# A change to a kernel

A Trainium2 kernel in raw Bass. Each change is traced through the code before it is run; then its result is given, and at the end why.

## The inputs

From the reference program:

~~~python
kernel_name = 'mk_conv_seq_d4_conv_nchw128_e1eb27'
~~~

The reference program's inputs, by name, type and shape:

~~~text
x: float32 [4, 128, 64, 64]
L0_conv_q_w: float32 [128, 128]
L0_conv_q_b: float32 [128]
L0_conv_v_w: float32 [128, 128]
L0_conv_v_b: float32 [128]
L0_conv_lw1_w: float32 [32, 128]
L0_conv_lw1_b: float32 [32]
L0_conv_lw2_w: float32 [1, 32]
L0_conv_lw2_b: float32 [1]
L0_conv_bw1_w: float32 [32, 128]
L0_conv_bw1_b: float32 [32]
L0_conv_bw2_w: float32 [1, 32]
L0_conv_bw2_b: float32 [1]
L0_conv_lin_w: float32 [128, 128, 3, 3]
L0_conv_lin_b: float32 [128]
L1_conv_W_in: float32 [128, 256]
L1_conv_K_conv: float32 [128, 1, 3, 3]
L1_conv_b_conv: float32 [128]
L1_conv_gamma: float32 [128]
L1_conv_beta: float32 [128]
L1_conv_W_dt: float32 [128, 136]
L1_conv_b_dt: float32 [136]
L1_conv_W_dtr: float32 [8, 128]
L1_conv_b_dtr: float32 [128]
L1_conv_A_log: float32 [128, 64]
L1_conv_D_param: float32 [128]
L1_conv_W_out: float32 [128, 128]
L2_conv_Wf: float32 [1, 128]
L2_conv_bf: float32 [1]
L2_conv_Wg: float32 [1, 128]
L2_conv_bg: float32 [1]
L2_conv_Wh: float32 [128, 128]
L2_conv_bh: float32 [128]
L3_conv_Win: float32 [512, 128]
L3_conv_conv_w: float32 [256, 1, 4]
L3_conv_conv_b: float32 [256]
L3_conv_Wx: float32 [40, 256]
L3_conv_Wdt: float32 [256, 8]
L3_conv_bdt: float32 [256]
L3_conv_A_log: float32 [256, 16]
L3_conv_D: float32 [256]
L3_conv_Wout: float32 [128, 256]
L3_conv_gn_w: float32 [128]
L3_conv_gn_b: float32 [128]
~~~

## The kernel

This version passes the check below. Parts that the changes do not touch are left out, as marked.

~~~python
from contextlib import ExitStack
import itertools
import numpy as _np
import concourse.bass as bass
from concourse import mybir
F32 = mybir.dt.float32
BF16 = mybir.dt.bfloat16
ALU = mybir.AluOpType
ACT = mybir.ActivationFunctionType
AX = mybir.AxisListType
B, C, H, W = 4, 128, 64, 64
N = H * W
T = N // 128
BANK = 512
NB = N // BANK
ds = bass.ds
def columns(widths):
    at, out = 0, {}
# ... lines 19 to 26 left out
def sparse_attention_layer(nc, x, w, weights_in, first_in, rest_in):
    CH = 1024
    NC = N // CH
# ... lines 30 to 38 left out
    with ctx:
        sb = lambda name, shape, dt=F32: ctx.enter_context(nc.sbuf_tensor("l0_" + name, shape, dt))
        sem = lambda name: ctx.enter_context(nc.semaphore("l0_" + name))
        wt = lambda name: w[:, L0_AT[name]]
# ... lines 43 to 67 left out
        ps = ctx.enter_context(nc.psum_tensor("l0_ps", [128, 8, BANK], F32))
# ... lines 69 to 93 left out
        def _(pe):
# ... lines 95 to 100 left out
            with pe.Fori(0, B) as b:
# ... lines 102 to 113 left out
                for j in range(NB // 2):
                    pe.wait_ge(v_out, b * NB + j + 1)
                    for p in range(2):
                        at = (2 * j + p) * BANK
# ... lines 118 to 127 left out
                for t in range(T):
                    p, at = t // 4 % 2, t // 8 * BANK + t % 4 * 128
# ... lines 130 to 147 left out
                def step(new, old, older, h):
# ... lines 149 to 158 left out
                    def transpose(g):
# ... lines 160 to 162 left out
                        for j in range(4):
                            at = (4 * g + j) * 128
# ... lines 165 to 194 left out
                for j in range(NB):
                    for tap in range(9):
                        dy, dx = tap // 3, tap % 3
                        at = L0_AT["lin_w"].start + tap * C
# ... lines 199 to 269 left out
        def _(dve):
# ... lines 271 to 278 left out
            with dve.Fori(0, B) as b:
# ... lines 280 to 282 left out
                for j in range(NB):
                    dve.wait_ge(v_mm, b * NB + j + 1)
                    nc.vector.tensor_tensor(vT[:, j * BANK:(j + 1) * BANK].rearrange("p (a c) -> p a c", a=4),
                                            ps[:, j, :].rearrange("p (a c) -> p a c", a=4),
                                            wt("v_b").unsqueeze(1).broadcast_to([128, 4, 128]),
                                            ALU.add).then_inc(v_out, 1)
# ... lines 289 to 368 left out
                for j in range(NB):
# ... lines 370 to 374 left out
                    nc.vector.tensor_tensor(part, part, lin[:, j % 2, :], ALU.add).then_inc(residual_done, 1)
# ... lines 376 to 378 left out
S1 = 64
R1 = 8
PARTS = 3
SEL = 32
DT_AT = PARTS * SEL
TURNED = (1, 2, 3, 5, 7, 8, 9, 11, 15, 18, 25, 26, 29, 31)
MADE = (0, 1, 3, 5, 8, 9, 13, 14, 15, 18, 19, 21, 29, 31)
FIRST_TURNED = min([(k, 0) for k in TURNED] + [(k, 1) for k in range(S1 // 2) if k not in MADE])
# ... lines 387 to 393 stand in the diff
    NC = N // CH
    NCH = B * NC
    PAIRS = S1 // 2
# ... lines 397 to 400 left out
    with ctx:
        sb = lambda name, shape, dt=F32: ctx.enter_context(nc.sbuf_tensor("l1_" + name, shape, dt))
        sem = lambda name: ctx.enter_context(nc.semaphore("l1_" + name))
        wt = lambda name: w[:, L1_AT[name]]
        ident = wt("ident")
        half = lambda j: slice(j * BANK, (j + 1) * BANK)
        taps = sb("taps", [128, 9, C])
# ... lines 408 to 415 left out
        du = sb("du", [128, 2, CH])
        duT = sb("duT", [128, 2, BLK, 128])
# ... lines 418 to 424 stand in the diff
        z3, rows_sb = usq, z1[0:S1, :]
        part = z2[0:PARTS * SEL, 0:CH // 2].bitcast(BF16)
# ... lines 427 to 432 left out
        conv_raw = xt[:].rearrange("p s n -> p (s n)")[:, 0:10 * C]
        ps = ctx.enter_context(nc.psum_tensor("l1_ps", [128, 8, BANK], F32))
        flat = lambda a: ps[:, a:a + 2, :].rearrange("p a b -> p (a b)")
        even_in, odd_in, y_sum = flat(0), flat(2), flat(4)
# ... lines 437 to 449 left out
        conv_mm = sem("conv_mm"); silu_out = sem("silu_out"); g_out = sem("g_out")
        b_mm = sem("b_mm"); inp_done = sem("inp_done"); xt_ready = sem("xt_ready"); xt_mm = sem("xt_mm")
        xt_made = sem("xt_made")
# ... lines 453 to 459 stand in the diff
                engine.wait_ge(signal, count)
        def window(unit):
            K, q = divmod(unit, S1)
            n = q // HS if K % 2 else 2 * USES - 1 - q // HS
            first = 4 * (n // 2) + n % 2 + (1 if K % 2 else 2)
            return slice(first, first + CH)
# ... lines 466 to 468 left out
        def along(K):
            return slice(None, None, -1) if K % 2 else slice(None)
        def turned_before(P):
            return P // PAIRS * len(TURNED) + sum(k < P % PAIRS for k in TURNED)
# ... lines 473 to 506 left out
        def _(pe):
# ... lines 508 to 537 left out
            def prep_c(K, p, j):
# ... lines 539 to 542 left out
                nc.tensor.matmul(prep_ps[0:S1, :], wt("c_w"), u[:, p, half(j)], start=True, stop=True).then_inc(bc_mm, 1)
# ... lines 544 to 570 left out
            def convolution(K, j, n):
                if n == 0:
                    at_least(pe, g_out, 2 * K + j)
                b, c = divmod(K, NC)
# ... lines 575 to 579 left out
                c0, c1 = max(0, -dx), min(W, W - dx)
                ins = nc.tensor.matmul(out[:, r0 - first:r1 - first, c0:c1], taps[:, 3 * (dy + 1) + dx + 1, :],
# ... lines 582 to 587 stand in the diff
                    pe.wait_ge(residual_done, 2 * K + 1)
                elif K + 2 < NCH:
# ... lines 590 to 594 left out
                nc.tensor.matmul(prep_ps, wt("out_w"), yg[:, half(j)], start=True, stop=True).then_inc(out_mm, 1)
# ... lines 596 to 604 left out
            def turn_back(P, odd):
                n = halves_before(P, odd)
                at_least(pe, scan_done, 2 * P + odd - 1)
                by_pool = odd and P % PAIRS in MADE
# ... lines 609 to 616 left out
                    ins.then_inc(xt_mm, 1)
            def add_pair(P, phase):
# ... lines 619 to 625 stand in the diff
                    pe.wait_ge(first_half_mm, P + 1)
                lower, upper = slice(0, 64), slice(64, 128)
                for own, other, j in ((lower, upper, phase), (upper, lower, 1 - phase)):
                    for odd, to in enumerate((own, other)):
                        ins = nc.tensor.matmul(ps[to, 4 + j, :], ident[own, own], hc[own, (2 * P + odd) % CS, half(j)],
                                               start=k == 0 and phase == 0, stop=k == PAIRS - 1 and phase == 1)
                if phase == 1:
                    ins.then_inc(sum_mm, 2)
# ... lines 634 to 654 left out
            for K in range(NCH):
                p = K % 2
                for k in range(PAIRS):
# ... lines 658 to 661 left out
                    if K + 1 < NCH:
# ... lines 663 to 675 left out
                            prep_delta(K + 1, k - 16)
                        if k in (25, 27):
# ... lines 678 to 683 stand in the diff
                        turn_back(P + 1, 0)
                    elif P + 1 < NCH * PAIRS:
# ... lines 686 to 692 left out
                project(NCH - 1, j)
        @block.scalar
# ... lines 695 to 702 stand in the diff
                nc.scalar.activation(root[:], var[:], ACT.Ln)
                act.drain()
                nc.scalar.activation(root[:], root[:], ACT.Exp, scale=-0.5).then_inc(root_ready, 1)
            def add_beta(K, p, j):
                act.wait_ge(u_scaled, 2 * K + j + 1)
                part_u = u[:, p, half(j)]
                nc.scalar.activation(part_u, part_u, ACT.Identity, bias=wt("beta")).then_inc(u_ready, 1)
            def bdt_copy(K, j):
# ... lines 711 to 714 left out
                nc.scalar.activation(rest[:, half(j)], prep_ps[0:DT_AT + R1, :], ACT.Identity,
# ... lines 716 to 731 left out
            def delta_copy(K, p, j):
# ... lines 733 to 736 left out
                nc.scalar.activation(delta[:, p, half(j)], prep_ps, ACT.Relu,
                                     bias=wt("dtr_b")).then_inc(delta_out, 1)
# ... lines 739 to 752 left out
            def silu(K, j):
# ... lines 754 to 756 left out
                nc.scalar.activation(cg[:, half(j)], conv_ps, ACT.Silu, bias=wt("conv_b")).then_inc(silu_out, 1)
                nc.scalar.preload_act_table_set("natural_log_exp_and_others")
            def decays(unit, p):
# ... lines 760 to 765 left out
                nc.scalar.activation(decay[:, unit % DS, :], crossed[:] if q % 2 else delta[:, p, :], ACT.Exp,
                                     scale=wt("A")[:, q:q + 1]).then_inc(decay_ready, 1)
            def turned_input(P, odd, p):
# ... lines 769 to 773 left out
                at = k if odd else SEL + TURNED.index(k)
# ... lines 775 to 785 left out
            nc.scalar.activation(wt("A"), wt("A"), ACT.Exp).then_inc(A_ready, 1)
# ... lines 787 to 850 left out
        def _(pool):
# ... lines 852 to 872 left out
            def soft_max(K, p):
                pool.wait_ge(exp_ln, 3 * K + 3)
                nc.gpsimd.tensor_tensor(delta[:, p, :], delta[:, p, :], z2[:], ALU.add).then_inc(low_ready, 1)
# ... lines 876 to 878 left out
            def soft_sum(K, p):
                pool.wait_ge(low_ready, 2 * K + 2)
                nc.gpsimd.tensor_tensor(delta[:, p, :], delta[:, p, :], z3[:], ALU.add).then_inc(delta_ready, 1)
            def input_rate(K, p):
# ... lines 883 to 892 stand in the diff
                pool.wait_ge(c_in[unit % CS], 16 * (unit // CS) + 16)
                nc.gpsimd.tensor_tensor(hc[:, unit % CS, :], h[:, unit % HS, window(unit)][:, along(K)], hc[:, unit % CS, :],
                                        ALU.mult).then_inc(hc_done, 1)
            def odd_input(P, p):
                K, k = divmod(P, PAIRS)
                if k == MADE[0]:
# ... lines 899 to 914 left out
            if 0 in MADE:
                odd_input(0, 0)
            for K in range(NCH):
                p = K % 2
                for k in range(PAIRS):
                    P = K * PAIRS + k
                    if P + 1 < NCH * PAIRS and (k + 1) % PAIRS in MADE:
                        odd_input(P + 1, p if k + 1 < PAIRS else 1 - p)
                    if K + 1 < NCH and k == 7:
# ... lines 924 to 931 stand in the diff
                        if k == 14:
                            split_rest(K + 1)
# ... lines 934 to 939 left out
                        if k == 22:
# ... lines 941 to 947 stand in the diff
                dve.wait_ge(var_mm, K + 1)
                nc.vector.tensor_scalar(var[:], prep_ps[:, 0:BLK], 1.0 / C, 1e-5, ALU.mult, ALU.add).then_inc(var_rstd, 1)
            def scale_u(K, p, j):
                dve.wait_ge(rstd_mm, 2 * K + j + 1)
                part_u = u[:, p, half(j)]
                nc.vector.scalar_tensor_tensor(out=part_u, in0=part_u, scalar=wt("gamma"), in1=prep_ps, op0=ALU.mult,
                                               op1=ALU.mult).then_inc(u_scaled, 1)
            def bt_copy(K, p):
                dve.wait_ge(bt_mm, K + 1)
                nc.vector.tensor_tensor(BT[:, p, :, :], prep_ps[:, 0:BLK * BTW].rearrange("p (t n) -> p t n", t=BLK),
                                        wt("bt_b").unsqueeze(1).broadcast_to([128, BLK, BTW]),
                                        ALU.add).then_inc(bt_ready, 1)
            def gate_conv(K, j):
                dve.wait_ge(silu_out, 2 * K + j + 1)
# ... lines 962 to 972 stand in the diff
                nc.vector.tensor_tensor(own, own, prep_ps, ALU.add).then_inc(residual_done, 1)
# ... lines 974 to 978 left out
            def scan(P, odd):
                unit = 2 * P + odd
                K, q = divmod(unit, S1)
                if odd or P % PAIRS in TURNED:
# ... lines 983 to 987 left out
                at = last_column(unit - S1) if K % NC else 0
                before = h[:, unit % HS, at:at + 1] if K % NC else zero[:]
                nc.vector.tensor_tensor_scan(h[:, unit % HS, window(unit)][:, along(K)], decay[:, unit % DS, :],
                                             odd_in if odd else even_in, before, ALU.mult, ALU.add).then_inc(scan_done, 1)
# ... lines 992 to 999 left out
            nc.vector.tensor_scalar(wt("A"), wt("A"), -1.0, None, ALU.mult).then_inc(setup, 1)
# ... lines 1001 to 1004 left out
            nc.vector.tensor_tensor(taps[:], conv_raw[:, C:].rearrange("p (t c) -> p t c", c=C),
                                    conv_raw[:, 0:C].unsqueeze(1).broadcast_to([128, 9, C]), ALU.mult).then_inc(taps_ready, 1)
            bt_copy(0, 0)
            even_input(0, 0)
            for K in range(NCH):
                p = K % 2
                for k in range(PAIRS):
                    P = K * PAIRS + k
# ... lines 1013 to 1022 stand in the diff
                    if k in (21, 22) and K:
                        residual(K - 1, k - 21)
                    if K + 1 < NCH:
                        if k == 5:
                            rstds(K + 1)
                        if k in (8, 9):
# ... lines 1029 to 1036 stand in the diff
L2_AT, L2_WIDTH = columns(L2_WEIGHTS)
def rank_one_attention_layer(nc, x, w, weights_in, x_dram):
    BANK_ORDER = [*range(1, NB), 0]
    ctx = ExitStack()
    with ctx:
        sb = lambda name, shape, dt=F32: ctx.enter_context(nc.sbuf_tensor("l2_" + name, shape, dt))
        sem = lambda name: ctx.enter_context(nc.semaphore("l2_" + name))
        wt = lambda name: w[:, L2_AT[name]]
# ... lines 1045 to 1048 left out
        hs = sb("hs", [128, 2, C])
# ... lines 1050 to 1058 left out
        ps = ctx.enter_context(nc.psum_tensor("l2_ps", [128, 8, BANK], F32))
        xb_ready = sem("xb_ready"); bank_free = sem("bank_free")
        g_mm = sem("g_mm"); g_out = sem("g_out"); f_mm = sem("f_mm"); f_out = sem("f_out")
        h_mm = sem("h_mm"); h_out = sem("h_out"); max_ready = sem("max_ready")
        exp_ready = sem("exp_ready"); hs_ready = sem("hs_ready"); tile_mm = sem("tile_mm"); sum_mm = sem("sum_mm")
# ... lines 1064 to 1066 left out
        def _(sp):
            for b in range(B):
                for j in range(0, NB, 2):
                    sp.wait_ge(bank_free, NB + b * NB + j + 2)
                    at = slice(b * N + j * BANK, b * N + (j + 2) * BANK)
                    sp.dma_start(x_dram[:, at], x[:, at]).then_inc(x_stored, 16)
            sp.wait_ge(x_stored, 16 * B * NB // 2)
        @block.tensor
        def _(pe):
            pe.sem_inc(tile_mm, 2)
            pe.wait_ge(weights_in, 16)
            with pe.Fori(0, B) as b:
# ... lines 1079 to 1089 left out
                for n, j in enumerate(BANK_ORDER):
                    pe.wait_ge(g_out, b * NB + n + 1)
# ... lines 1092 to 1097 left out
                def tile(t, s, start=False, stop=False):
                    pe.wait_ge(hs_ready, b * T + t + 1)
                    for j in range(NB):
                        ins = nc.tensor.matmul(ps[:, j, :], hs[:, s, :], E[:, s, j * BANK:(j + 1) * BANK], start=start,
                                               stop=stop)
                        if stop:
                            ins.then_inc(sum_mm, 1)
# ... lines 1105 to 1111 left out
                pe.wait_ge(sum_mm, b * NB + NB)
                pe.sem_inc(tile_mm, 1)
        @block.scalar
        def _(act):
            act.wait_ge(weights_in, 16)
            with act.Fori(0, B) as b:
                for n, j in enumerate(BANK_ORDER):
                    act.wait_ge(g_mm, b * NB + n + 1)
                    nc.scalar.activation(g[:, j * BANK:(j + 1) * BANK], ps[:, j, :], ACT.Identity,
                                         bias=wt("g_b")).then_inc(g_out, 1)
# ... lines 1122 to 1129 left out
        def _(dve):
            dve.sem_inc(bank_free, NB)
            dve.wait_ge(weights_in, 16)
            with dve.Fori(0, B) as b:
                nc.vector.tensor_copy(xb[:], x[:, ds(b * N, N)]).then_inc(xb_ready, 1)
                for n, j in enumerate(BANK_ORDER):
                    if j == 0:
                        dve.wait_ge(f_mm, b + 1)
                        nc.vector.tensor_scalar(f[:], ps[:, 0, 0:T], wt("f_b"), None, ALU.add).then_inc(f_out, 1)
                    dve.wait_ge(g_out, b * NB + n + 1)
# ... lines 1140 to 1152 left out
                for n, j in enumerate(BANK_ORDER):
                    dve.wait_ge(h_mm, b * NB + n + 1)
                    nc.vector.tensor_tensor(hT[:, j * BANK:(j + 1) * BANK].rearrange("p (a c) -> p a c", a=4),
                                            ps[:, j, :].rearrange("p (a c) -> p a c", a=4),
                                            wt("h_b").unsqueeze(1).broadcast_to([128, 4, C]), ALU.add).then_inc(h_out, 1)
# ... lines 1158 to 1164 left out
                for j in range(NB):
                    dve.wait_ge(sum_mm, b * NB + j + 1)
                    part = x[:, ds(b * N + j * BANK, BANK)]
                    nc.vector.tensor_tensor(part, part, ps[:, j, :], ALU.add).then_inc(bank_free, 1)
                dve.drain()
DI = 256
TI = DI // 128
S3 = 16
R3 = 8
K3 = 4
PAD = K3 - 1
GROUP = 32
ODD_AT = S3 // 2
C_AT = S3
# ... lines 1179 to 1185 stand in the diff
    L = B * N
    CH = 1024
    NCH = L // CH
    NK = 2 * NCH
    NS = NK * TI
    PAIRS = S3 // 2
    BLK = CH // 128
    HS, DS, CS, XS = 4, 4, 8, 4
    USES = TI * S3 // HS
    ctx = ExitStack()
    with ctx:
        sb = lambda name, shape, dt=F32: ctx.enter_context(nc.sbuf_tensor("l3_" + name, shape, dt))
        sem = lambda name: ctx.enter_context(nc.semaphore("l3_" + name))
# ... lines 1199 to 1201 left out
        wt = lambda name: w[:, L3_AT[name]]
        ident = wt("ident")
        col = lambda name, i, n=1: w[:, L3_AT[name].start + i:L3_AT[name].start + i + n]
        half = lambda j: slice(j * BANK, (j + 1) * BANK)
# ... lines 1206 to 1208 left out
        slots = lambda at, n: ring[:, at * CH:(at + n) * CH].rearrange("p (s n) -> p s n", s=n)
# ... lines 1210 to 1213 left out
        gate = sb("gate", [128, TI, CH])
# ... lines 1215 to 1217 left out
        duT = sb("duT", [128, 2, BLK, 128])
        BT = sb("BT", [128, 2, BLK, S3])
# ... lines 1220 to 1226 stand in the diff
        recon = sb("recon", [128, CH])
        loaded = sb("loaded", [128, CH])
# ... lines 1229 to 1231 left out
        ps = ctx.enter_context(nc.psum_tensor("l3_ps", [128, 8, BANK], F32))
        flat = lambda a: ps[:, a:a + 2, :].rearrange("p a b -> p (a b)")
        even_in, odd_in, y_sum = flat(0), flat(2), flat(4)
# ... lines 1235 to 1238 left out
        u_mm = sem("u_mm"); u_raw = sem("u_raw"); gate_raw = sem("gate_raw"); u_out = sem("u_out"); z_mm = sem("z_mm"); gate_out = sem("gate_out")
        gate_stored = sem("gate_stored"); gate_loaded = sem("gate_loaded")
# ... lines 1241 to 1245 left out
        b_mm = sem("b_mm"); inp_done = sem("inp_done"); xt_ready = sem("xt_ready"); xt_made = sem("xt_made"); xt_mm = sem("xt_mm")
        decay_ready = sem("decay_ready"); scan_done = sem("scan_done")
# ... lines 1248 to 1254 stand in the diff
            if count > 0:
                engine.wait_ge(signal, count)
        def place(K):
            d, c = divmod(K, NCH)
            return (NCH - 1 - c) * CH if d else c * CH
        forward = lambda K: K < NCH
        in_time = lambda K: forward(K) == (K % 2 == 0)
        def turned(P):
            return P % PAIRS in TURNED3[forward(P // PAIRS // TI)]
        def made(P):
            return P % PAIRS in MADE3[forward(P // PAIRS // TI)]
        turned_before = [0, *itertools.accumulate(int(turned(P)) for P in range(NS * PAIRS))]
        made_before = [0, *itertools.accumulate(int(made(P)) for P in range(NS * PAIRS))]
# ... lines 1268 to 1281 left out
        with nc.Block() as block:
            @block.sync
            def _(sp):
                def load_x(K):
# ... lines 1286 to 1289 left out
                    at = place(K)
# ... lines 1291 to 1293 left out
                def store_rows(K):
                    sp.wait_ge(rest_out, 2 * K + 2)
                    sp.dma_start(rows_dram[K * S3:(K + 1) * S3, :], rest[C_AT:C_AT + S3, :]).then_inc(rows_stored, 16)
# ... lines 1297 to 1310 left out
                def store_gate(S):
                    K, e = divmod(S, TI)
                    sp.wait_ge(gate_out, 2 * S + 2)
                    sp.dma_start(gate_dram[:, e * L + place(K):e * L + place(K) + CH], gate[:, e, :])\
                        .then_inc(gate_stored, 16)
                def load_gate(S):
                    K, e = divmod(S, TI)
                    sp.wait_ge(gated_ready, S - 1)
                    sp.wait_ge(gate_stored, 16 * NCH * TI)
                    at_least(sp, gate_loaded, 16 * (S - NCH * TI))
                    sp.dma_start(gate[:, e, :], gate_dram[:, e * L + place(K):e * L + place(K) + CH])\
                        .then_inc(gate_loaded, 16)
# ... lines 1323 to 1358 left out
            def _(pe):
                def conv(n, some):
# ... lines 1361 to 1365 left out
                    for k in some:
                        at = j * BANK + (k if forward(K) else PAD - k)
# ... lines 1368 to 1371 left out
                def project_z(S, j):
                    K, e = divmod(S, TI)
                    at = PAD + j * BANK
# ... lines 1375 to 1388 left out
                def project_delta(T, j):
                    e = T % TI
                    nc.tensor.matmul([V, U][j], w[DT_AT:DT_AT + R3, L3_AT["dtr_w"].start + e * 128:L3_AT["dtr_w"].start + (e + 1) * 128],
                                     rest[DT_AT:DT_AT + R3, half(j)], start=True, stop=True).then_inc(delta_mm, 1)
                def turn_du(T, j):
                    pe.wait_ge(du_ready, T + 1)
                    for t in range(4):
                        at = j * BANK + t * 128
                        ins = nc.tensor.transpose([V, U][j][:, t * 128:(t + 1) * 128], du[:, T % 2, at:at + 128], ident)
                    ins.then_inc(duT_mm, 1)
                def project_out(K, j):
                    pe.wait_ge(gated_ready, 2 * K + 2)
# ... lines 1401 to 1426 left out
                        ins.then_inc(xt_mm, 1)
                def add_pair(P, phase):
# ... lines 1429 to 1435 stand in the diff
                        pe.wait_ge(first_half_mm, P + 1)
                    lower, upper = slice(0, 64), slice(64, 128)
                    for own, other, j in ((lower, upper, phase), (upper, lower, 1 - phase)):
                        for odd, to in enumerate((own, other)):
                            ins = nc.tensor.matmul(ps[to, 4 + j, :], ident[own, own], hc[own, (2 * P + odd) % CS, half(j)],
                                                   start=r == 0 and phase == 0, stop=r == PAIRS - 1 and phase == 1)
                    if phase == 1:
# ... lines 1443 to 1452 stand in the diff
                            pe.wait_ge(rest_out, 2 * K + 4)
                        elif K > 1:
# ... lines 1455 to 1464 left out
                    if r == 2 and forward(K):
# ... lines 1466 to 1479 left out
                    if r == 5:
                        if forward(K):
                            pe.wait_ge(gate_out, 2 * S + 2)
# ... lines 1483 to 1533 left out
                for P in (NS * PAIRS - 2, NS * PAIRS - 1):
# ... lines 1535 to 1539 left out
            @block.scalar
            def _(act):
# ... lines 1542 to 1548 stand in the diff
                    at_least(act, gated_ready, S - 1)
                    at_least(act, gate_stored, 16 * (S - 1))
                    nc.scalar.activation(gate[:, S % TI, half(j)], [V, U][j], ACT.Identity).then_inc(gate_raw, 1)
                def silu_raw(S, n):
                    K, e, j = n // 4, n // 2 % 2, n % 2
                    own = u[:, K % 2, e, half(j)]
                    act.wait_ge(u_raw, S + 1)
                    nc.scalar.activation(own, own, ACT.Silu).then_inc(u_out, 1)
                    own = gate[:, S % TI, half(0)]
                    act.wait_ge(gate_raw, S + 1)
                    nc.scalar.activation(own, own, ACT.Silu).then_inc(gate_out, 1)
# ... lines 1560 to 1566 stand in the diff
                    act.wait_ge(z_mm, 2 * S + j + 1)
                    at_least(act, gated_ready, S - 1)
                    at_least(act, gate_stored, 16 * (S - 1))
                    nc.scalar.activation(gate[:, e, half(j)], [V, U][j], ACT.Silu).then_inc(gate_out, 1)
                def exp_set():
                    nc.scalar.preload_act_table_set("natural_log_exp_and_others")
                def rest_copy(K, j):
# ... lines 1574 to 1578 left out
                    nc.scalar.activation(rest[:, half(j)], [U, V][j], ACT.Copy).then_inc(rest_out, 1)
                def split_high(K):
                    act.wait_ge(rest_out, 2 * K + 2)
                    nc.scalar.activation(part[:], rest[0:PARTS * SEL, :], ACT.Identity,
                                         scale=col("below_top", 0)[0:PARTS * SEL, :]).then_inc(part_ready, 1)
                def split_middle(K):
                    act.wait_ge(rest_ready, K + 1)
                    nc.scalar.activation(part[:], rest[0:PARTS * SEL, :], ACT.Identity,
                                         scale=col("below_top", 1)[0:PARTS * SEL, :]).then_inc(part_ready, 1)
                def delta_copy(T, j):
# ... lines 1589 to 1592 left out
                    nc.scalar.activation(delta[:, T % 2, half(j)], [V, U][j], ACT.Relu,
                                         bias=col("dtr_b", T % TI)).then_inc(delta_out, 1)
# ... lines 1595 to 1607 left out
                def result_copy(K, j):
                    act.wait_ge(out_mm, 2 * K + j + 1)
                    at_least(act, recon_stored, 16 * K)
                    nc.scalar.activation(recon[:, half(j)], [U, V][j], ACT.Copy).then_inc(recon_ready, 1)
                def decays(unit):
# ... lines 1613 to 1618 left out
                    nc.scalar.activation(decay[:, unit % DS, :], (crossed if q % 2 else delta)[:, S % 2, :], ACT.Exp,
                                         scale=col("A", S % TI * S3 + q)).then_inc(decay_ready, 1)
                def turned_input(P, odd):
# ... lines 1622 to 1626 left out
                    n, at = halves_before(P, odd), odd * (S3 // 2) + r
# ... lines 1628 to 1672 left out
                nc.scalar.activation(wt("A"), wt("A"), ACT.Exp).then_inc(A_ready, 1)
# ... lines 1674 to 1703 left out
            def _(pool):
# ... lines 1705 to 1717 left out
                def soft_max(T):
                    pool.wait_ge(exp_ln, 3 * T + 3)
                    nc.gpsimd.tensor_tensor(delta[:, T % 2, :], delta[:, T % 2, :], z2[:], ALU.add).then_inc(max_ready, 1)
                def soft_sum(T):
                    pool.wait_ge(max_ready, T + 1)
                    pool.wait_ge(low_ready, T + 1)
                    nc.gpsimd.tensor_tensor(delta[:, T % 2, :], delta[:, T % 2, :], z3[:], ALU.add).then_inc(delta_ready, 1)
                def input_rate(T):
                    K, e = divmod(T, TI)
                    pool.wait_ge(delta_ready, T + 1)
# ... lines 1728 to 1741 stand in the diff
                    pool.wait_ge(duT_out, 2 * S + 2)
                    pool.wait_ge(bt_ready, K + 1)
# ... lines 1744 to 1746 left out
                    at = S3 // 2 + r
                    nc.gpsimd.tensor_tensor(into, duT[:, S % 2, :, :],
                                            BT[:, K % 2, :, at:at + 1].broadcast_to([128, BLK, 128]),
                                            ALU.mult).then_inc(xt_made, 1)
                def product(unit):
# ... lines 1752 to 1754 left out
                    along = slice(None) if in_time(K) else slice(None, None, -1)
                    nc.gpsimd.tensor_tensor(hc[:, unit % CS, :], h[:, unit % HS, window(unit)][:, along],
                                            hc[:, unit % CS, :], ALU.mult).then_inc(hc_done, 1)
# ... lines 1758 to 1763 left out
                for P in range(NS * PAIRS):
                    S, r = divmod(P, PAIRS)
                    if P + 1 < NS * PAIRS and made(P + 1):
# ... lines 1767 to 1774 stand in the diff
                        if r == 5:
                            split_last(S // TI + 1)
                    if S + 1 < NS:
                        if r == 2:
                            soft_low(S + 1)
                            soft_max(S + 1)
                        if r == 3:
# ... lines 1782 to 1801 stand in the diff
                    dve.wait_ge(recon_loaded, 16 * (K - NCH) + 16)
                    nc.vector.tensor_tensor(recon[:, half(j)], loaded[:, half(j)], [U, V][j], ALU.add).then_inc(recon_ready, 1)
                    dve.wait_ge(recon_ready, 2 * K + j + 1)
                    nc.vector.bn_stats(stats[:, place(K) // BANK + j, :], recon[:, half(j)])
                def even_input(P):
                    S, r = divmod(P, PAIRS)
# ... lines 1808 to 1811 left out
                def scan(P, odd):
# ... lines 1813 to 1823 left out
                    at = last_column(unit - TI * S3) if K % NCH else 0
                    before = h[:, unit % HS, at:at + 1] if K % NCH else zero[:]
                    x_now = odd_in if odd else even_in
                    nc.vector.tensor_tensor_scan(h[:, unit % HS, window(unit)][:, into], decay[:, unit % DS, order],
                                                 x_now[:, order], before, ALU.mult, ALU.add).then_inc(scan_done, 1)
# ... lines 1829 to 1842 left out
                for k in range(K3):
                    nc.vector.tensor_tensor(taps[:, k, :], conv_rows[:, k * DI:(k + 1) * DI], wt("u_w"), ALU.mult)
                dve.wait_ge(A_ready, 1)
                nc.vector.tensor_scalar(wt("A"), wt("A"), -1.0, None, ALU.mult).then_inc(setup, 1)
                bt_copy(0)
                even_input(0)
                for P in range(NS * PAIRS):
                    S, r = divmod(P, PAIRS)
# ... lines 1851 to 1861 stand in the diff
        NF = L // FC
        agg = small[:, 0:2 * B].rearrange("p (b a) -> p b a", b=B)
        dev, gmean, scale, shift, std = (small[:, (i + 2) * B:(i + 3) * B] for i in range(5))
        pairs = lambda at: ring[:, at * FC:(at + 2) * FC].rearrange("p (s n) -> p s n", s=2)
# ... lines 1866 to 1869 left out
        with nc.Block() as block:
            @block.sync
            def _(sp):
                def load(i):
                    at = slice(i * FC, (i + 1) * FC)
                    sp.dma_start(buf[:, i % 2, :], recon_dram[:, at]).then_inc(buf_in[i % 2], 16)
                    sp.dma_start(skip[:, i % 2, :], x_dram[:, at]).then_inc(buf_in[i % 2], 16)
# ... lines 1877 to 1906 left out
            def _(dve):
# ... lines 1908 to 1918 left out
                nc.vector.tensor_tensor(dev, dev, agg[:, :, 1], ALU.add).then_inc(norm_steps, 1)
                dve.wait_ge(group_mm, 2)
                nc.vector.tensor_scalar(dev, ps[:, 1, 0:B], 1e-5, None, ALU.add).then_inc(norm_steps, 1)
# ... lines 1922 to 1924 left out
                nc.vector.tensor_scalar(scale, scale, wt("gn_w"), None, ALU.mult)
# ... lines 1926 to 1928 left out
                nc.vector.tensor_scalar(shift, shift, -1.0, wt("gn_b"), ALU.mult, ALU.add).then_inc(norm_steps, 1)
                for i in range(NF):
                    dve.wait_ge(silu_done, i + 1)
                    nc.vector.tensor_tensor(res[:, i % 2, :], res[:, i % 2, :], skip[:, i % 2, :],
                                            ALU.add).then_inc(res_done, 1)
def network(nc, x_in, w0, w1, conv1, w2, w3, conv3, select, out):
    with ExitStack() as ctx:
        sem = lambda name: ctx.enter_context(nc.semaphore(name))
# ... lines 1937 to 1968 left out
def column(a):
    return a[:, None]
# ... lines 1971 to 1981 left out
def layer1_arrays(W_in, K_conv, b_conv, gamma, beta, W_dt, b_dt, W_dtr, b_dtr, A_log, D_param, W_out):
    by_unit = _np.arange(S1).reshape(2, S1 // 2).T.reshape(-1)
    even_B, all_C = slice(R1, R1 + SEL), R1 + S1 + by_unit
    turned_B = [*range(R1 + SEL, R1 + S1), *(R1 + k for k in TURNED)]
    low_rank = _np.zeros((128, C), _np.float32)
    low_rank[DT_AT:DT_AT + R1] = W_dtr
    below_top = _np.zeros((128, 2), _np.float32)
    below_top[SEL:3 * SEL, 0] = 1
    below_top[2 * SEL:3 * SEL, 1] = 1
    entries = [("in_w", 0, W_in[:, :C]), ("bdt_w", DT_AT, W_dt[:, :R1]), ("c_w", 0, W_dt[:, all_C]),
               ("bt_w", 0, W_dt[:, turned_B]), ("bt_b", 0, rows(b_dt[turned_B])), ("dtr_w", 0, low_rank),
               ("out_w", 0, W_out), ("ident", 0, _np.eye(128)), ("ones", 0, _np.ones((128, 1))),
               ("A", 0, _np.where(_np.arange(S1) % 2, _np.roll(A_log[:, by_unit], 64, 0), A_log[:, by_unit])),
# ... lines 1995 to 2001 stand in the diff
def layer2_arrays(Wf, bf, Wg, bg, Wh, bh):
    return packed(L2_AT, L2_WIDTH, [("h_w", 0, Wh.T), ("f_w", 0, Wf.T), ("g_w", 0, Wg.T), ("h_b", 0, rows(bh)),
                                    ("f_b", 0, rows(bf)), ("g_b", 0, rows(bg))])
def layer3_arrays(Win, conv_w, conv_b, Wx, Wdt, bdt, A_log, D, Wout, gn_w, gn_b):
    by_unit = _np.arange(S3).reshape(2, S3 // 2).T.reshape(-1)
    B_rows, C_rows = Wx[R3:R3 + S3], Wx[R3 + S3:]
    entries = [("u_w", 0, Win[:DI].T), ("z_w", 0, Win[DI:].T), ("gn_w", 0, column(gn_w)),
               ("gn_b", 0, column(gn_b)), ("ident", 0, _np.eye(128))]
    for e in range(TI):
        own = slice(e * 128, (e + 1) * 128)
        for a in range(PARTS):
            entries.append(("bc_w", e * 128 + a * SEL, B_rows[:S3 // 2, own].T))
        entries += [("bc_w", e * 128 + DT_AT, Wx[:R3, own].T), ("bc_w", e * 128 + ODD_AT, B_rows[S3 // 2:, own].T),
# ... lines 2015 to 2021 stand in the diff
    below_top = _np.zeros((128, 2), _np.float32)
    below_top[SEL:3 * SEL, 0] = 1
    below_top[2 * SEL:3 * SEL, 1] = 1
    low_rank = _np.zeros((128, DI), _np.float32)
    low_rank[DT_AT:DT_AT + R3] = Wdt.T
    entries += [("dtr_w", 0, low_rank), ("group_mean", 0, group_mean), ("below_top", 0, below_top),
                ("minus_one", 0, _np.full((128, 1), -1))]
    return packed(L3_AT, L3_WIDTH, entries), rows(conv_w[:, 0].T.reshape(K3 * DI))
def one_hot_rows():
    return _np.concatenate([_np.eye(SEL)] * PARTS).astype(mybir.dt.np(BF16))
# ... lines 2032 to 2034 left out
    own = lambda layer: {k[len(layer) + 1:]: _np.asarray(v) for k, v in inputs.items() if k.startswith(layer)}
# ... lines 2036 to 2047 left out
~~~

## The check

Each version is built for the chip and then run in the instruction-level simulator with its race detector on. The run must end, and the outputs must be finite and agree with the reference within bounds. A version can fail by a data race, a semaphore race, a deadlock, NaN or inf, wrong values, a read of memory that it has not written, or a refusal by the build. The simulator fills memory that was never written with NaN and refuses most reads of bytes that still belong to an earlier tile.

## Change 1, to the kernel above

~~~diff
--- before.py
+++ after.py
@@ -387,7 +387,7 @@
 BTW = SEL + len(TURNED)
 L1_WEIGHTS = [("in_w", C), ("bdt_w", DT_AT + R1), ("c_w", S1), ("bt_w", BTW), ("bt_b", BTW), ("dtr_w", C),
               ("out_w", C), ("ident", C), ("ones", 1), ("A", S1), ("below_top", 2), ("minus_one", 1), ("bdt_b", 1), ("c_b", 1),
-              ("conv_b", 1), ("gamma", 1), ("beta", 1), ("dtr_b", 1), ("D", 1)]
+              ("conv_b", 1), ("gamma", 1), ("beta", 1), ("dtr_b", 1), ("D", C)]
 L1_AT, L1_WIDTH = columns(L1_WEIGHTS)
 def scan_layer(nc, x, w, sel, weights_in, conv_weights):
     CH = 1024
@@ -418,7 +418,7 @@
         BT = sb("BT", [128, 2, BLK, BTW])
         stack = sb("stack", [PARTS * SEL, 2, CH], BF16)
         cg = sb("cg", [128, CH])
-        yg = sb("yg", [128, CH + 4])[:, 2:CH + 2]
+        yg = sb("yg", [128, CH])
         usq = sb("usq", [128, CH])
         rest = sb("rest", [DT_AT + R1, CH])
         z1, z2 = sb("z1", [128, CH + 4])[:, 2:CH + 2], sb("z2", [128, CH])
@@ -453,7 +453,7 @@
         decay_ready = sem("decay_ready"); scan_done = sem("scan_done")
         c_in = [sem(f"c_in_{i}") for i in range(CS)]
         crossed_in = sem("crossed_in"); first_half_mm = sem("first_half_mm")
-        hc_done = sem("hc_done"); sum_mm = sem("sum_mm"); y_out = sem("y_out"); yg_ready = sem("yg_ready")
+        hc_done = sem("hc_done"); sum_mm = sem("sum_mm"); yg_ready = sem("yg_ready")
         out_mm = sem("out_mm"); residual_done = sem("residual_done")
         def at_least(engine, signal, count):
             if count > 0:
@@ -582,6 +582,9 @@
                                        xs[:, r0 + dy:r1 + dy, c0 + dx:c1 + dx], start=n == 0, stop=n == 8)
                 if n == 8:
                     ins.then_inc(conv_mm, 1)
+            def add_skip(K, p, j):
+                for own in (slice(0, 64), slice(64, 128)):
+                    nc.tensor.matmul(ps[own, 4 + j, :], wt("D")[own, own], u[own, p, half(j)], start=False, stop=False)
             def project(K, j):
                 pe.wait_ge(yg_ready, K + 1)
                 if j:
@@ -619,7 +622,7 @@
                 K, k = divmod(P, PAIRS)
                 if phase == 0:
                     if k == 0:
-                        at_least(pe, y_out, K)
+                        at_least(pe, yg_ready, K)
                     pe.wait_ge(hc_done, 2 * P + 2)
                     at_least(pe, sum_mm, 2 * P)
                 else:
@@ -678,6 +681,8 @@
                             prep_duT(K + 1, 1 - p, (k - 25) // 2)
                     if k in (21, 22) and K:
                         project(K - 1, k - 21)
+                    if k in (4, 6):
+                        add_skip(K, p, k // 6)
                     if P > 1:
                         add_pair(P - 2, 0)
                     if k + 1 in TURNED:
@@ -695,8 +700,6 @@
         def _(act):
             def u_copy(K, p, j):
                 act.wait_ge(u_mm, 2 * K + j + 1)
-                if j == 0:
-                    at_least(act, y_out, K - 1)
                 nc.scalar.activation(u[:, p, half(j)], prep_ps, ACT.Identity).then_inc(u_out, 1)
             def roots(K):
                 act.wait_ge(var_rstd, 2 * K + 1)
@@ -883,10 +886,6 @@
                 pool.wait_ge(delta_ready, K + 1)
                 pool.wait_ge(u_ready, 2 * K + 2)
                 nc.gpsimd.tensor_tensor(du[:, p, :], delta[:, p, :], u[:, p, :], ALU.mult).then_inc(du_ready, 1)
-            def add_conv(K):
-                pool.wait_ge(g_out, 2 * K + 2)
-                pool.wait_ge(y_out, K + 1)
-                nc.gpsimd.tensor_tensor(yg[:], yg[:], cg[:], ALU.add).then_inc(yg_ready, 1)
             def product(unit):
                 K, q = divmod(unit, S1)
                 pool.wait_ge(scan_done, unit + 1)
@@ -924,8 +923,6 @@
                         newton(K + 1)
                     product(2 * P)
                     product(2 * P + 1)
-                    if k == 4 and K:
-                        add_conv(K - 1)
                     if K + 1 < NCH:
                         if k == 3:
                             squares(K + 1, 1 - p)
@@ -941,7 +938,6 @@
                             soft_sum(K + 1, 1 - p)
                         if k == 23:
                             input_rate(K + 1, 1 - p)
-            add_conv(NCH - 1)
         @block.vector
         def _(dve):
             def rstds(K):
@@ -962,11 +958,11 @@
                 part_g = cg[:, half(j)]
                 nc.vector.scalar_tensor_tensor(out=part_g, in0=conv_ps, scalar=wt("conv_b"), in1=part_g, op0=ALU.add,
                                                op1=ALU.mult).then_inc(g_out, 1)
-            def add_y(K, p):
+            def add_y(K):
                 dve.wait_ge(sum_mm, (K + 1) * S1)
                 at_least(dve, out_mm, 2 * K)
-                nc.vector.scalar_tensor_tensor(out=yg[:], in0=u[:, p, :], scalar=wt("D"), in1=y_sum, op0=ALU.mult,
-                                               op1=ALU.add).then_inc(y_out, 1)
+                dve.wait_ge(g_out, 2 * K + 2)
+                nc.vector.tensor_tensor(yg[:], y_sum, cg[:], ALU.add).then_inc(yg_ready, 1)
             def residual(K, j):
                 dve.wait_ge(out_mm, 2 * K + j + 1)
                 own = x[:, K * CH + j * BANK:K * CH + (j + 1) * BANK]
@@ -1013,10 +1009,10 @@
                     scan(P, 0)
                     scan(P, 1)
                     if k == 1 and K:
-                        add_y(K - 1, 1 - p)
+                        add_y(K - 1)
                     if P + 1 < NCH * PAIRS and k + 1 not in TURNED:
                         even_input(P + 1, p if k + 1 < PAIRS else 1 - p)
-                    if k == 1 and K:
+                    if k == 0 and K:
                         gate_conv(K - 1, 1)
                     if k == 21:
                         gate_conv(K, 0)
@@ -1029,8 +1025,8 @@
                             scale_u(K + 1, 1 - p, k - 8)
                         if k == 15:
                             bt_copy(K + 1, 1 - p)
-            add_y(NCH - 1, (NCH - 1) % 2)
             gate_conv(NCH - 1, 1)
+            add_y(NCH - 1)
             for j in range(2):
                 residual(NCH - 1, j)
 L2_WEIGHTS = [("h_w", C), ("f_w", 1), ("g_w", 1), ("h_b", C), ("f_b", 1), ("g_b", 1)]
@@ -1179,7 +1175,7 @@
 TURNED3 = {True: (6,), False: (3, 6)}
 MADE3 = {True: (2, 6), False: (2, 6)}
 L3_WEIGHTS = [("u_w", DI), ("z_w", DI), ("bc_w", TI * 128), ("dtr_w", DI), ("out_w", DI), ("ident", C),
-              ("A", TI * S3), ("conv_b", TI), ("dtr_b", TI), ("D", TI), ("gn_w", 1), ("gn_b", 1),
+              ("A", TI * S3), ("conv_b", TI), ("dtr_b", TI), ("D", DI), ("gn_w", 1), ("gn_b", 1),
               ("group_mean", C), ("below_top", 2), ("minus_one", 1)]
 L3_AT, L3_WIDTH = columns(L3_WEIGHTS)
 def two_way_scan_layer(nc, x_dram, w, w3, conv3, sel, weights_in, retired, out):
@@ -1220,7 +1216,7 @@
         stack = sb("stack", [PARTS * SEL, 2, CH], BF16)
         z1 = sb("z1", [128, CH + 4])[:, 2:CH + 2]
         z2, z3 = sb("z2", [128, CH]), sb("z3", [128, CH])
-        yg = sb("yg", [128, 3, CH + 4])[:, :, 2:CH + 2]
+        yg = sb("yg", [128, 3, CH])
         rest = sb("rest", [128, CH])
         part = sb("part", [PARTS * SEL, CH], BF16)
         conv_rows = z1[:]
@@ -1248,7 +1244,7 @@
         c_in = [sem(f"c_in_{i}") for i in range(CS)]
         first_half_mm = sem("first_half_mm")
         crossed_in = [sem(f"crossed_in_{i}") for i in range(2)]
-        hc_done = sem("hc_done"); sum_mm = sem("sum_mm"); y_out = sem("y_out"); gated_ready = sem("gated_ready")
+        hc_done = sem("hc_done"); sum_mm = sem("sum_mm"); gated_ready = sem("gated_ready")
         out_mm = sem("out_mm"); recon_ready = sem("recon_ready"); recon_stored = sem("recon_stored")
         recon_loaded = sem("recon_loaded")
         def at_least(engine, signal, count):
@@ -1429,7 +1425,7 @@
                     S, r = divmod(P, PAIRS)
                     if phase == 0:
                         if r == 0:
-                            at_least(pe, y_out, S)
+                            at_least(pe, gated_ready, S)
                         pe.wait_ge(hc_done, 2 * P + 2)
                         at_least(pe, sum_mm, 2 * P)
                     else:
@@ -1443,10 +1439,18 @@
                         ins.then_inc(sum_mm, 2)
                     else:
                         ins.then_inc(first_half_mm, 1)
+                def add_skip(S, j):
+                    K, e = divmod(S, TI)
+                    at = L3_AT["D"].start + e * 128
+                    for own in (slice(0, 64), slice(64, 128)):
+                        nc.tensor.matmul(ps[own, 4 + j, :], w[own, at + own.start:at + own.stop], u[own, K % 2, e, half(j)],
+                                         start=False, stop=False)
                 def pieces(S, r):
                     K, e = divmod(S, TI)
                     n = 2 * S + 6
                     more = S + 1 < NS
+                    if r in (3, 5):
+                        add_skip(S, r // 5)
                     if r == 0 and more:
                         pe.wait_ge(duT_out, 2 * S + 2)
                         if e == 1:
@@ -1542,7 +1546,6 @@
                 def raw_u(n):
                     K, e, j = n // 4, n // 2 % 2, n % 2
                     act.wait_ge(u_mm, n + 1)
-                    at_least(act, y_out, 2 * K + e - 3)
                     nc.scalar.activation(u[:, K % 2, e, half(j)], [U, V][j], ACT.Identity, bias=col("conv_b", e)).then_inc(u_raw, 1)
                 def raw_z(S, j):
                     act.wait_ge(z_mm, 2 * S + j + 1)
@@ -1560,7 +1563,6 @@
                 def silu_u(n):
                     K, e, j = n // 4, n // 2 % 2, n % 2
                     act.wait_ge(u_mm, n + 1)
-                    at_least(act, y_out, 2 * K + e - 3)
                     nc.scalar.activation(u[:, K % 2, e, half(j)], [U, V][j], ACT.Silu, bias=col("conv_b", e)).then_inc(u_out, 1)
                 def silu_z(S, j):
                     e = S % TI
@@ -1728,14 +1730,6 @@
                     pool.wait_ge(u_out, 4 * K + 2 * e + 2)
                     nc.gpsimd.tensor_tensor(du[:, T % 2, :], delta[:, T % 2, :], u[:, K % 2, e, :],
                                             ALU.mult).then_inc(du_ready, 1)
-                def gating(S):
-                    K, e = divmod(S, TI)
-                    pool.wait_ge(y_out, S + 1)
-                    if forward(K):
-                        pool.wait_ge(gate_out, 2 * S + 2)
-                    else:
-                        pool.wait_ge(gate_loaded, 16 * (S - NCH * TI) + 16)
-                    nc.gpsimd.tensor_tensor(yg[:, S % 3, :], yg[:, S % 3, :], gate[:, e, :], ALU.mult).then_inc(gated_ready, 1)
                 def odd_input(P):
                     S, r = divmod(P, PAIRS)
                     K = S // TI
@@ -1767,8 +1761,6 @@
                         odd_input(P + 1)
                     product(2 * P)
                     product(2 * P + 1)
-                    if r == 6 and S:
-                        gating(S - 1)
                     if S % TI == 1 and S // TI + 1 < NK:
                         if r == 1:
                             split_rest(S // TI + 1)
@@ -1782,20 +1774,22 @@
                             soft_sum(S + 1)
                         if r == 4:
                             input_rate(S + 1)
-                gating(NS - 1)
             @block.vector
             def _(dve):
                 def bt_copy(K):
                     dve.wait_ge(bt_mm, K + 1)
                     rest_turned = V[:, 0:BLK * SEL].rearrange("p (t n) -> p t n", t=BLK)
                     nc.vector.tensor_copy(BT[:, K % 2, :, :], rest_turned[:, :, 0:S3]).then_inc(bt_ready, 1)
-                def add_y(S):
+                def gating(S):
                     K, e = divmod(S, TI)
                     dve.wait_ge(sum_mm, (S + 1) * S3)
                     if S >= 3:
                         dve.wait_ge(out_mm, 2 * ((S - 3) // TI) + 2)
-                    nc.vector.scalar_tensor_tensor(out=yg[:, S % 3, :], in0=u[:, K % 2, e, :], scalar=col("D", e),
-                                                   in1=y_sum, op0=ALU.mult, op1=ALU.add).then_inc(y_out, 1)
+                    if forward(K):
+                        dve.wait_ge(gate_out, 2 * S + 2)
+                    else:
+                        dve.wait_ge(gate_loaded, 16 * (S - NCH * TI) + 16)
+                    nc.vector.tensor_tensor(yg[:, S % 3, :], y_sum, gate[:, e, :], ALU.mult).then_inc(gated_ready, 1)
                 def result(K, j):
                     dve.wait_ge(out_mm, 2 * K + j + 1)
                     dve.wait_ge(recon_stored, 16 * K)
@@ -1851,11 +1845,11 @@
                     scan(P, 0)
                     scan(P, 1)
                     if r == 1 and S:
-                        add_y(S - 1)
+                        gating(S - 1)
                     if P + 1 < NS * PAIRS and not turned(P + 1):
                         even_input(P + 1)
                     pieces(S, r)
-                add_y(NS - 1)
+                gating(NS - 1)
                 for j in range(2):
                     result(NK - 1, j)
         FC = 2048
@@ -1995,7 +1989,7 @@
                ("below_top", 0, below_top), ("minus_one", 0, _np.full((128, 1), -1)),
                ("bdt_b", 0, column(_np.concatenate([b_dt[even_B]] * PARTS + [b_dt[:R1]]))),
                ("c_b", 0, column(b_dt[all_C])), ("conv_b", 0, column(b_conv)), ("gamma", 0, column(gamma)),
-               ("beta", 0, column(beta)), ("dtr_b", 0, column(b_dtr)), ("D", 0, column(D_param))]
+               ("beta", 0, column(beta)), ("dtr_b", 0, column(b_dtr)), ("D", 0, _np.diag(D_param))]
     entries += [("bdt_w", a * SEL, W_dt[:, even_B]) for a in range(PARTS)]
     taps = rows(K_conv[:, 0].transpose(1, 2, 0).reshape(9 * C))
     return packed(L1_AT, L1_WIDTH, entries), _np.concatenate([W_in[:, C:], taps], 1)
@@ -2015,7 +2009,7 @@
                     ("bc_w", e * 128 + C_AT, C_rows[by_unit][:, own].T), ("out_w", e * 128, Wout[:, own].T),
                     ("A", e * S3, _np.where(_np.arange(S3) % 2, _np.roll(A_log[own][:, by_unit], 64, 0), A_log[own][:, by_unit])),
                     ("conv_b", e, column(conv_b[own])),
-                    ("dtr_b", e, column(bdt[own])), ("D", e, column(D[own]))]
+                    ("dtr_b", e, column(bdt[own])), ("D", e * 128, _np.diag(D[own]))]
     group_mean = _np.zeros((C, C), _np.float32)
     for first in range(0, C, GROUP):
         group_mean[first:first + GROUP, first:first + GROUP] = 1 / GROUP
~~~

### Trace

1. Inventory, in diff order.
- `L1_WEIGHTS`: "D" grows from 1 to C columns.
- L1 `yg`: plain `[128, CH]`.
- L1 `y_out` semaphore removed.
- New L1 `add_skip`: PE matmuls into `ps[own, 4 + j, :]`, banks 4 and 5, reading `wt("D")` and `u`.
- L1 `add_pair`: its k == 0 wait moves to `yg_ready`.
- L1 PE loop: `add_skip` at k 4 (j=0) and k 6 (j=1).
- `u_copy`: wait on `y_out` dropped.
- Pool `add_conv` and its two calls removed.
- DVE `add_y`: now `y_sum + cg`, waits on `g_out`, increments `yg_ready`.
- `gate_conv(K-1, 1)` moves to k 0; the tail order is swapped.
- L3: "D" grows to DI columns, `yg` unpadded, `y_out` removed, `add_pair` waits `gated_ready`, new `add_skip` at r 3 and 5, `raw_u`/`silu_u` waits dropped, gating moves from Pool to DVE.
- Host arrays: `_np.diag` of D for both layers.

2. Is the algebra right? Old: yg = u*D + y_sum, then + cg. New: y_sum contains D*u, then + cg. `wt("D")[own, own]` is a 64x64 diagonal block, so its transpose is itself, and output rows `own` get D*u of rows `own`. L3 takes columns `at + own.start` with `at = D.start + e*128`, where the host puts `_np.diag(D[own])` at e*128. Values agree.

3. Does `start=False` find an opened group? L1 pair k=0 is added at iteration k=2 (`add_pair(P - 2, 0)`). Phase 0 has start=True for lower rows to bank 4, both partition halves, and for upper rows to bank 5, both halves. All four regions are cleared there. The skip at k=4 and k=6 comes later in the same chunk, and pair 31 is only added at k=1 of the next chunk. The term lands in chunk K's sum.

4. Is `u` complete when PE reads it at k=4? Pool's `input_rate` waits `u_ready` 2K+2 before making du. The transposes, scans and `hc_done` of chunk K follow from du, and PE at k=2 has waited on `hc_done` for pair 0 of that chunk. That chain orders `add_beta` before the skip.

5. Removed wait in `u_copy(K)`: slot p was last read by `add_skip(K-2)`, at k 4 and 6. `u_copy` still waits `u_mm` 2K+j+1, from PE matmuls issued for chunk K, after those skips. The Trainium skill (TensorE page) states that MATMULs start and complete in program order, so the count covers the skips. In L3, work n=2S+6 fills the slot last used by S-1, whose skips ran in S-1. The du products, which also read u, feed later PE work. No loss there.

6. New L1 `add_y(K-1)` at k=1: `sum_mm` (K)*64, `out_mm` 2K-2, `g_out` 2K. The increments of `g_out` come from `gate_conv(K-1,0)` at k=21 and `gate_conv(K-1,1)` at k=0, both earlier on the same queue. At the tail, `gate_conv(NCH-1,1)` now precedes `add_y(NCH-1)`, so no self-deadlock. Placement of `silu(K-1,1)` on ACT is left out; no printed line contradicts k=0. The operands are one PSUM and one SBUF input, legal on VectorE.

7. Reading banks 4 and 5 against the next group: pair 0 of chunk K waits `yg_ready` K, which is `add_y(K-1)` done. For K=1 the count is 1. L3 is the same with `gated_ready` S. The Pool wait `gated_ready` replaces nothing else printed. L3 `gating(S-1)` at r=1 waits `gate_out` 2S forward; `pieces(S-1, 5)` on PE already waits for that count, so it is met. Backward it waits 16*(S-1-NCH*TI)+16 on `gate_loaded`, and the load needs only `gated_ready` S-2 for that half.

8. Space: L1 weights grow by 127*4 = 508 bytes, L3 by 254*4 = 1016, less 16 and 48 from `yg`. Growth is small and the total cannot be formed.

9. Neighbours of the skip on PE. Which row tile writes which bank and quadrant? In `add_pair`, phase 0: rows 0-63 write bank 4 on partitions 0-63 and 64-127; rows 64-127 write bank 5 on both. Phase 1 swaps the banks. Between phases stands `pe.wait_ge(first_half_mm, P + 1)`, and between pairs `at_least(pe, sum_mm, 2 * P)`. Both counts are incremented by PE itself, so they exist only to separate PE from PE.

10. The Trainium skill (PSUM page) says different row tiles may not access the same PSUM bank at once and that software must synchronise them; two such writes of one tiling mode into one bank x quadrant raise a collision. Do the skips keep this?

Chunk 0, k=4, P=4: `add_skip(0, 0, 0)` issues rows 0-63 to `ps[0:64, 4]`, then rows 64-127 to `ps[64:128, 4]`. Neither has an increment.

Next comes `add_pair(2, 0)`: it waits `hc_done` 6 and `sum_mm` 4. The latter is posted by pair 1's phase 1, issued before the skip. Then rows 0-63 write `ps[0:64, 4]`, and rows 0-63 write `ps[64:128, 4]`. The last one meets the skip's rows 64-127 write to `ps[64:128, 4]`, same bank and quadrants, different row tile, and no wait covers the skip.

11. Does `hc_done` 6 close it? That count comes from Pool's products of units 4 and 5, which do not depend on the skip. No. In-order completion does not close it either, since row-tiled matmuls run concurrently with starts about 4 ns apart.

12. k=6, j=1: the skip's rows 0-63 write `ps[0:64, 5]`; `add_pair(4, 0)` then has rows 64-127 write `ps[0:64, 5]`. `sum_mm` 8 again predates the skip. Same gap.

13. Before the skip at k=4: pair 1's phase 1 had rows 64-127 write `ps[0:64, 4]`; the skip's rows 0-63 write the same place with no wait of its own on `sum_mm`. Lines 686-692 between them are left out, so this side stays open. L3's skips have no wait or increment either; their place against `add_pair` is left out.

14. Weighing: arithmetic, group opening, `u` reuse, the gate order and the removed `y_out` waits all hold. The skip's unsynchronised row tiles in banks 4 and 5 at k=4 are the first and only fault found, exactly what the two self-waits in `add_pair` guard. The forecast is a PSUM conflict reported as a race in layer 1; the uncertainty is whether the detector treats PE queue order as enough.

Verdict before the run: it fails with a data race (chance of passing: 40 in 100).

### Result

The version failed with a data race.

~~~text
PsumBankConflict: PSUM bank conflict (core 0): PE WRITE(l1_ps) and the earlier PE WRITE(l1_ps) both use PSUM bank 4, partitions 0-31, and nothing orders them: the earlier instruction is PE instruction #10327 and engine PE is only synchronized with PE instructions through #10321. PSUM collision: two Tensor Engine matmuls from different row tiles (stationary operands at SBUF partitions 64 and 0, tiling mode 64x64) write the same PSUM bank quadrant (partitions 0-63 and 0-63) without ordering. The PE array runs different row tiles of one tiling mode concurrently; on trn2 this is NRT error 1004 (PSUM_COLLISION) at 4 or more fp32 columns per matmul and silently wrong sums at 1-2 columns.
Prior Instruction I-4269 :  PE Matmult out=[dt.float32@l1_ps_set+2048:[[4096, 64], [1, 512]]] in=[dt.float32@l1_hc_set+461824:[[7168, 64], [1, 512]], dt.float32@w1_sb_set+63044:[[974, 64], [1, 64]]] start_tensor_calc=False stop_tensor_calc=False tile_size=(64, 64) tile_position=(64, 0)  update:S[l1_sum_mm]+=2
Current Instruction I-4281 :  PE Matmult out=[dt.float32@l1_ps_set+2048:[[4096, 64], [1, 512]]] in=[dt.float32@l1_u_set:[[2048, 64], [1, 512]], dt.float32@w1_sb_set+846:[[974, 64], [1, 64]]] start_tensor_calc=False stop_tensor_calc=False tile_size=(64, 64) tile_position=(0, 0) 
~~~

## Trying a fix

Step 13's open side fired: I-4269, rows 64-127 with `l1_sum_mm` += 2, against skip I-4281, rows 0-63, in bank 4. Steps 10-12 hold afterwards. Layer 3's skip also lacks ordering. Each skip half must follow `add_pair`'s row tile and waits, so it belongs there.

~~~diff
--- before.py
+++ after.py
@@ -583,7 +583,4 @@
                 if n == 8:
                     ins.then_inc(conv_mm, 1)
-            def add_skip(K, p, j):
-                for own in (slice(0, 64), slice(64, 128)):
-                    nc.tensor.matmul(ps[own, 4 + j, :], wt("D")[own, own], u[own, p, half(j)], start=False, stop=False)
             def project(K, j):
                 pe.wait_ge(yg_ready, K + 1)
@@ -630,4 +627,6 @@
                 lower, upper = slice(0, 64), slice(64, 128)
                 for own, other, j in ((lower, upper, phase), (upper, lower, 1 - phase)):
+                    if k == 2:
+                        nc.tensor.matmul(ps[own, 4 + j, :], wt("D")[own, own], u[own, K % 2, half(j)], start=False, stop=False)
                     for odd, to in enumerate((own, other)):
                         ins = nc.tensor.matmul(ps[to, 4 + j, :], ident[own, own], hc[own, (2 * P + odd) % CS, half(j)],
@@ -682,6 +681,4 @@
                     if k in (21, 22) and K:
                         project(K - 1, k - 21)
-                    if k in (4, 6):
-                        add_skip(K, p, k // 6)
                     if P > 1:
                         add_pair(P - 2, 0)
@@ -1433,4 +1430,9 @@
                     lower, upper = slice(0, 64), slice(64, 128)
                     for own, other, j in ((lower, upper, phase), (upper, lower, 1 - phase)):
+                        if r == 2:
+                            K, e = divmod(S, TI)
+                            at = L3_AT["D"].start + e * 128
+                            nc.tensor.matmul(ps[own, 4 + j, :], w[own, at + own.start:at + own.stop], u[own, K % 2, e, half(j)],
+                                             start=False, stop=False)
                         for odd, to in enumerate((own, other)):
                             ins = nc.tensor.matmul(ps[to, 4 + j, :], ident[own, own], hc[own, (2 * P + odd) % CS, half(j)],
@@ -1440,16 +1442,8 @@
                     else:
                         ins.then_inc(first_half_mm, 1)
-                def add_skip(S, j):
-                    K, e = divmod(S, TI)
-                    at = L3_AT["D"].start + e * 128
-                    for own in (slice(0, 64), slice(64, 128)):
-                        nc.tensor.matmul(ps[own, 4 + j, :], w[own, at + own.start:at + own.stop], u[own, K % 2, e, half(j)],
-                                         start=False, stop=False)
                 def pieces(S, r):
                     K, e = divmod(S, TI)
                     n = 2 * S + 6
                     more = S + 1 < NS
-                    if r in (3, 5):
-                        add_skip(S, r // 5)
                     if r == 0 and more:
                         pe.wait_ge(duT_out, 2 * S + 2)
~~~

In pair 2 of each group, each row tile writes its skip into the bank it already owns in that phase, behind the `sum_mm` or `first_half_mm` wait and before the phase's increment. The two phases cover both halves of `u` once, after pair 0 opened the regions, and no count changes. The remaining risk is a fault that this one hid: `silu` against `gate_conv` at k 0, the reuse of `u` in layer 3, or the space total. Chance of passing: 77 in 100.

The patched version passed the check.

The run confirms that no race is left in the simulator; it was not run on a chip. The patch cures the fault: the skips keep their arithmetic and come under waits and increments that already stood, with no new semaphore. "must follow `add_pair`'s row tile and waits" is too strong, since a wait before a separate skip and a counted increment after it would also order it. The layer 3 hunk was not tested alone. The try's "Layer 3's skip also lacks ordering" rests on left-out lines: the skips have no wait of their own, but the place of `pieces` against `add_pair` is not printed.

## Why change 1 failed

The rule comes from the Trainium skill's PSUM page and from the message: two TensorE writes from different row tiles of one tiling mode may not meet unordered in one bank quadrant, and the program has to separate them. Before the change, `at_least(pe, sum_mm, 2 * P)` and `pe.wait_ge(first_half_mm, P + 1)` did so, because all writes to banks 4 and 5 in the printed lines of layers 1 and 3 came from `add_pair`.

At 512 columns per matmul the page and the message give error 1004 (not run).

The trace in hindsight. The forecast of a data race in layer 1 was right. Step 9 set out the self-waits, and step 10 gave the rule. Step 9 goes too far in saying that both counts exist only to separate PE from PE: `add_y` on the Vector engine also waits on `sum_mm`.

Step 13 described exactly the reported pair, but left it open because of left-out lines; the message settles it. Steps 10 to 12 name the later neighbours, skip before `add_pair`. Those gaps are real in the code but are not the pair reported. Step 14 names the right skip, the one at k=4, but that skip writes only bank 4; bank 5 is written by the skip at k=6.

Step 7 misnames an engine: "The Pool wait `gated_ready`" is PE's wait, `at_least(pe, gated_ready, S)`. The load in that step also waits on `gate_stored` and on earlier `gate_loaded` counts, which its "only" leaves out; its conclusion on the reuse of banks 4 and 5 stands.

The doubt about whether PE queue order suffices is settled: it does not. The gaps of steps 10 and 12, and the unwaited layer 3 skips, are gone from the patched version.

To carry over. When a matmul is added among row-tiled matmuls into shared PSUM banks, compare its row tile and bank quadrants with the matmuls before it and after it. Where the tiling mode is the same, the row tiles differ and a bank quadrant is shared, look for a wait on a completion count or an explicit drain that orders the two; PE queue order alone is not enough.
